# A change to a kernel

A Trainium2 kernel in Tile for eight cores. Each change is traced through the code before it is run; then its result is given, and at the end why.

## The inputs

From the reference program:

~~~python
kernel_name = 'mk_prb_d1_jaxref_r8_5d4ddb'
_drawn_inputs = setup_float32
def setup_float32(seed: int=0):
    np.random.seed(seed)
    _w = jnp.asarray
    def _L0_attn_setup():
        import jax, jax.numpy as jnp
        import numpy as np
        B, S, D = (2, 256, 128)
        H, DH = (16, 64)
        SCALE = DH ** (-0.5)
        key = jax.random.key(0)
        ks = jax.random.split(key, 5)
        def w(k, shape):
            return jax.random.normal(k, shape, dtype=jnp.float32) * 0.02
        return {'x': jax.random.normal(ks[0], (B, S, D), dtype=jnp.float32), 'Wq': w(ks[1], (D, H * DH)), 'Wk': w(ks[2], (D, H * DH)), 'Wv': w(ks[3], (D, H * DH)), 'Wo': w(ks[4], (H * DH, D)), 'bo': jnp.zeros((D,), dtype=jnp.float32)}
    _L0_attn_in = _L0_attn_setup()
    def _L0_ffn_setup():
        import jax, jax.numpy as jnp
        import numpy as np
        B, T, D, E = (4, 128, 128, 8)
        HD = 4 * D
        key = jax.random.key(0)
        k1, k2, k3, k4 = jax.random.split(key, 4)
        std = 0.5 * D ** (-0.5)
        bound = 3.0 ** 0.5 * std
        x = jax.random.normal(k1, (B, T, D), dtype=jnp.float32)
        router_w = jax.random.normal(k2, (E, D), dtype=jnp.float32) * 0.02
        expert_fc = jax.random.uniform(k3, (E, D, HD), dtype=jnp.float32, minval=-bound, maxval=bound)
        expert_proj = jax.random.normal(k4, (E, D, HD), dtype=jnp.float32) * 0.02
        return {'x': x, 'router_w': router_w, 'expert_fc': expert_fc, 'expert_proj': expert_proj}
    _L0_ffn_in = _L0_ffn_setup()
    _d = {'L0_attn_x': _L0_attn_in['x'], 'L0_attn_Wq': _L0_attn_in['Wq'], 'L0_attn_Wk': _L0_attn_in['Wk'], 'L0_attn_Wv': _L0_attn_in['Wv'], 'L0_attn_Wo': _L0_attn_in['Wo'], 'L0_attn_bo': _L0_attn_in['bo'], 'L0_ffn_router_w': _L0_ffn_in['router_w'], 'L0_ffn_expert_fc': _L0_ffn_in['expert_fc'], 'L0_ffn_expert_proj': _L0_ffn_in['expert_proj']}
    _x0 = _d['L0_attn_x']
    _d['L0_attn_x'] = jax.random.normal(jax.random.fold_in(jax.random.key(0), 1), (1, 2048, 128), dtype=_x0.dtype)
    del _x0
    return _d
def setup_float32(seed=0):
    import zlib
    import numpy as np
    out = dict(_drawn_inputs(seed))
    spreads = {'L0_attn_bo': (0.0, 0.316)}
    factors = {'L0_attn_Wq': 8.0, 'L0_attn_Wk': 8.0, 'L0_attn_Wv': 8.0, 'L0_attn_Wo': 8.0}
    for name, (base, spread) in spreads.items():
        noise = np.random.default_rng([zlib.crc32(name.encode()), seed]).standard_normal(out[name].shape)
        drawn = base * np.exp(spread * noise) if base else spread * noise
        out[name] = jnp.asarray(drawn.astype(out[name].dtype))
    for name, factor in factors.items():
        out[name] = (out[name] * factor).astype(out[name].dtype)
    return out
def setup_inputs():
    return {k: jnp.asarray(v).astype(jnp.bfloat16) for k, v in setup_float32(0).items()}
~~~

## The kernel

This version passes the check below.

~~~python
from contextlib import ExitStack
import concourse.bass as bass
from concourse import mybir
from concourse.masks import make_identity
BF = mybir.dt.bfloat16
F32 = mybir.dt.float32
ALU = mybir.AluOpType
ACTF = mybir.ActivationFunctionType
AX = mybir.AxisListType
ENG = mybir.EngineType
CORES = ("core_a", "core_b", "hbm")
GROUP = [list(range(8))]
LIMIT = 64.0
def input_shard_spec():
    return {
        "L0_attn_x": (None, CORES, None),
        "L0_attn_Wq": (None, CORES),
        "L0_attn_Wk": (None, CORES),
        "L0_attn_Wv": (None, CORES),
        "L0_ffn_expert_proj": (CORES, None, None),
    }
def sync_dep(tc, later, earlier, why):
    tc.add_manual_dep(later.ins, earlier.ins.name,
                      mybir.DependencyInfo(mybir.DependencyClass.Sync, mybir.DependencyReason.DATA), reason=why)
def kernel(tc, ins, outs):
    nc = tc.nc
    out = outs[0]
    x, wq, wk, wv = (ins["L0_attn_" + n] for n in ("x", "Wq", "Wk", "Wv"))
    wo, bo = ins["L0_attn_Wo"], ins["L0_attn_bo"]
    rw, fc, proj = (ins["L0_ffn_" + n] for n in ("router_w", "expert_fc", "expert_proj"))
    with tc.sbuf_pool(name="const", bufs=1) as cp, tc.sbuf_pool(name="work", bufs=2) as wp, \
            tc.sbuf_pool(name="pp", bufs=9) as pp, \
            tc.psum_pool(name="ps", bufs=2) as ps, tc.psum_pool(name="pb", bufs=2) as pb, tc.psum_pool(name="pa", bufs=1) as pa, \
            tc.manual_schedule(engines={ENG.PE, ENG.Activation, ENG.DVE, ENG.SP, ENG.Pool}), ExitStack() as stack:
        def C(shape, dt, name):
            return cp.tile(shape, dt, name=name)
        def S():
            return ps.tile([128, 2, 512], F32, name="S", tag="S")
        def B(dt=F32):
            return pb.tile([128, 512 if dt == F32 else 1024], dt, name="B", tag="B")
        exchange = []
        def gather(dst, src):
            cc, sems = exchange[-1]
            sem = next(sems)
            cc.wait_inc(sem, cc.remote_dma_broadcast_einops(dst, src, remote_sem=sem, repeat="R p f -> S p R f"), acquire=[dst])
        def alltoall(dst, src):
            cc, sems = exchange[-1]
            sem = next(sems)
            cc.wait_inc(sem, cc.remote_dma_broadcast_einops(dst, src, remote_sem=sem, rearrange="R p S f -> S p R f"),
                        acquire=[dst])
        xt = [C([128, 128], BF, f"xt{t}") for t in range(2)]
        wk_s, wq_s, wv_s = C([128, 128], BF, "wk_s"), C([128, 128], BF, "wq_s"), C([128, 128], BF, "wv_s")
        nc.sync.dma_start(out=xt[0][:], in_=x[0, 0:128])
        nc.gpsimd.dma_start(out=wk_s[:], in_=wk[:, :])
        nc.sync.dma_start(out=xt[1][:], in_=x[0, 128:256])
        nc.sync.dma_start(out=wq_s[:], in_=wq[:, :])
        nc.sync.dma_start(out=wv_s[:], in_=wv[:, :])
        rw_s = C([8, 128], BF, "rw_s")
        nc.sync.dma_start(out=rw_s[:], in_=rw[:, :])
        pj_s = C([128, 512], BF, "pj_s")
        nc.sync.dma_start(out=pj_s[:], in_=proj[0])
        eps = C([128, 1], F32, "eps")
        nc.vector.memset(eps[:], 1e-5)
        warm = wp.tile([128, 1], F32, name="warm")
        nc.scalar.activation(warm[:], eps[:], ACTF.Sqrt)
        acc = [pa.tile([128, 512], F32, name=f"acc{i}") for i in range(2)]
        zero = C([128, 512], BF, "zero")
        nc.vector.memset(zero[:], 0.0)
        def spin(n, w=512):
            for _ in range(n):
                nc.tensor.matmul(acc[1][:, 0:w], lhsT=zero[:, 0:128], rhs=zero[:, 0:w], start=True, stop=True)
        spin(6)
        ident = C([128, 128], BF, "ident")
        make_identity(nc, ident[:])
        ones = C([128, 128], BF, "ones")
        nc.gpsimd.memset(ones[:], 1.0)
        iota8 = C([128, 8], F32, "iota8")
        nc.gpsimd.iota(iota8[:], pattern=[[1, 8]], base=0, channel_multiplier=0,
                       allow_small_or_imprecise_dtypes=True)
        v1 = C([128, 16, 2, 65], BF, "v1")
        nc.gpsimd.memset(v1[:, :, :, 64:65], 1.0)
        xall = [C([128, 8, 32 * nb], BF, f"xall{g}") for g, nb in enumerate((1, 3, 4))]
        pjt = C([128, 8, 512], BF, "pjt")
        kT = C([128, 2048], BF, "kT")
        qT = C([128, 8, 256], BF, "qT")
        otr = [C([128, 8, 128], BF, f"otr{t}") for t in range(2)]
        yall = [C([128, 8, 128], BF, f"yall{t}") for t in range(2)]
        accf = C([128, 2, 128], F32, "accf")
        og = [C([128, 8, 128], BF, f"og{u}") for u in range(2)]
        rest = C([128, 2, 8, 32], BF, "rest")
        ksq, qsq = C([128, 2048], BF, "ksq"), C([128, 2048], BF, "qsq")
        big = C([128, 4], BF, "big")
        y7 = [C([128, 128], BF, f"y7{u}") for u in range(2)]
        bigs = C([128, 8, 4], BF, "bigs")
        heads = C([128, 2], BF, "heads")
        unsafe = C([1, 1], mybir.dt.int32, "unsafe")
        mask = C([128, 2, 8], F32, "mask")
        xown = C([128, 2, 128], BF, "xown")
        shared = xall + [pjt, otr[0], otr[1], yall[0], yall[1], og[0], og[1], rest, bigs]
        cc = stack.enter_context(tc.collective(replica_groups=GROUP, shared_outs=[t[:] for t in shared], sems=19))
        exchange.append((cc, iter(cc.sems)))
        mvs, sds, xtp, evac = [], [], [], []
        raw = ps.tile([128, 2, 1024], BF, name="raw", tag="S")
        for t in range(2):
            nc.tensor.transpose(raw[:, 0, t * 128:(t + 1) * 128], xt[t][:], ident[:])
        for t in range(2):
            st = wp.tile([128, 6], F32, name="st")
            mv = C([128, 2], F32, f"mv{t}")
            nc.vector.bn_stats(out=st[:], in_=xt[t][:])
            nc.vector.bn_aggr(out=mv[:], in_=st[:])
            sd = wp.tile([128, 1], F32, name="sd")
            nc.scalar.activation(sd[:], mv[:, 1:2], ACTF.Sqrt, bias=eps[:])
            sds.append(sd)
            mvs.append(mv)
        for t in range(2):
            rstd = wp.tile([128, 1], F32, name="rstd")
            nc.vector.reciprocal(rstd[:], sds[t][:])
            xn = wp.tile([128, 128], BF, name="xn")
            nc.vector.tensor_scalar(out=xn[:], in0=xt[t][:], scalar1=mvs[t][:, 0:1], scalar2=rstd[:],
                                    op0=ALU.subtract, op1=ALU.mult)
            xtp.append(B(BF))
            nc.tensor.transpose(xtp[t][:, 0:128], xn[:], ident[:])
        evac.append(nc.vector.tensor_copy(xown[:, 0], xtp[0][:, 0:128]))
        nc.tensor.transpose(raw[:, 0, 256:264], rw_s[:], ident[0:8, 0:8])
        evac.append(nc.vector.tensor_copy(xown[:, 1], xtp[1][:, 0:128]))
        nc.scalar.activation(warm[:], eps[:], ACTF.Exp)
        xraw = C([128, 264], BF, "xraw")
        nc.vector.tensor_copy(xraw[:], raw[:, 0, 0:264])
        bo_b = C([128, 128], BF, "bo_b")
        wo_s = C([128, 8, 128], BF, "wo_s")
        fc_s = [C([128, 2, 512], BF, f"fc_s{i}") for i in range(4)]
        late = [nc.sync.dma_start(out=fc_s[i][:], in_=fc[2 * i:2 * i + 2].rearrange("e d h -> d e h")) for i in range(4)]
        late.append(nc.sync.dma_start(out=bo_b[:], in_=bo[:].unsqueeze(0).broadcast_to([128, 128])))
        late.append(nc.sync.dma_start(out=wo_s[:], in_=wo.rearrange("(r p) d -> p r d", p=128)))
        for d in late:
            sync_dep(tc, d, evac[1], "the exchange of the tokens goes first on the DMA engines")
        for c in range(4):
            nc.tensor.matmul(acc[0][:, c * 128:(c + 1) * 128], lhsT=pj_s[:, c * 128:(c + 1) * 128], rhs=ident[:],
                             start=(c == 0), stop=True, skip_group_check=True)
        pjo = C([128, 512], BF, "pjo")
        nc.scalar.copy(pjo[:], acc[0][:])
        gather(xall[0][:], xown[:, 0, 0:32])
        gather(xall[1][:], xown[:, 0, 32:128])
        gather(xall[2][:], xown[:, 1])
        gather(pjt[:], pjo[:])
        nc.gpsimd.memset(heads[:], 0.0)
        nc.gpsimd.memset(heads[0:64, 0:1], 1.0)
        nc.gpsimd.memset(heads[64:128, 1:2], 1.0)
        lgs = C([128, 3, 8], F32, "lgs")
        def routing_mm():
            lg = B()
            for t in range(3):
                nc.tensor.matmul(lg[:, t * 8:t * 8 + 8], lhsT=xraw[:, t * 128:(t + 1) * 128] if t < 2 else ones[:],
                                 rhs=xraw[:, 256:264], start=(t == 0), stop=True, skip_group_check=True)
            nc.vector.tensor_copy(lgs[:].rearrange("p t e -> p (t e)"), lg[:, 0:24])
        mx8 = C([128, 2, 8], F32, "mx8")
        ix8 = C([128, 2, 8], mybir.dt.uint32, "ix8")
        ixf = C([128, 2], F32, "ixf")
        off = C([128, 2, 8], F32, "off")
        def routing_mean():
            for t in range(2):
                nc.gpsimd.tensor_scalar(out=off[:, t], in0=lgs[:, 2], scalar1=mvs[t][:, 0:1], scalar2=None, op0=ALU.mult)
            nc.gpsimd.tensor_tensor(lgs[:, 0:2], lgs[:, 0:2], off[:], op=ALU.subtract)
        def routing():
            for t in range(2):
                nc.vector.max(out=mx8[:, t], in_=lgs[:, t])
                nc.vector.max_index(out=ix8[:, t], in_max=mx8[:, t], in_values=lgs[:, t])
        def masks():
            nc.gpsimd.tensor_copy(ixf[:], ix8[:, :, 0])
            for t in range(2):
                nc.gpsimd.tensor_scalar(out=mask[:, t], in0=iota8[:], scalar1=ixf[:, t:t + 1], scalar2=None,
                                        op0=ALU.is_equal)
            for t in range(2):
                nc.gpsimd.tensor_tensor(accf[:, t], xt[t][:], bo_b[:], op=ALU.add)
        def square(dst, src):
            nc.gpsimd.tensor_tensor(dst, src, src, op=ALU.mult)
        def block(b):
            g, i = (0, 0) if b < 1 else (1, b - 1) if b < 4 else (2, b - 4)
            return xall[g][:, :, 32 * i:32 * i + 32]
        def keys(k, nk):
            g, i = (0, k) if k < 2 else (1, k - 2) if k < 8 else (2, k - 8)
            return xall[g][:].rearrange("p r f -> p (r f)")[:, i * 128:(i + nk) * 128]
        def q_mm(dst, j):
            nc.tensor.matmul(dst, lhsT=wq_s[:], rhs=block(j),
                             start=True, stop=True, skip_group_check=True)
        def q_one(j):
            s = B()
            q_mm(s[:, 0:256], j)
            nc.vector.tensor_copy(qT[:, j], s[:, 0:256])
        def q_two(j):
            s = B()
            q_mm(s[:, 0:256], j)
            q_mm(s[:, 256:512], j + 1)
            nc.vector.tensor_copy(qT[:, j:j + 2].rearrange("p j q -> p (j q)"), s[:])
        def k_mm(dst, k0, nk):
            nc.tensor.matmul(dst, lhsT=wk_s[:], rhs=keys(k0, nk), start=True, stop=True, skip_group_check=True)
        def k_copy(src, k0, nk):
            nc.vector.tensor_copy(kT[:, k0 * 128:(k0 + nk) * 128], src)
        def k_four(s, k0):
            k_mm(s[:], k0, 4)
            k_copy(s[:], k0, 4)
        def v_four(s, k0):
            for i in range(4):
                k = k0 + i
                nc.tensor.matmul(s[:, i * 128:(i + 1) * 128], lhsT=keys(k, 1), rhs=wv_s[:],
                                 start=(i == 0), stop=True, skip_group_check=True)
            nc.vector.tensor_copy(v1[:, k0:k0 + 4, :, 0:64], s[:].rearrange("p (k h d) -> p k h d", k=4, h=2))
        sS, pS, accs = {}, {}, {}
        def QK(n):
            j, kk = n // 8, n % 8
            s = sS[n] = S()
            ni, q0, nq = (2, 0, 256) if j < 7 else (4, 128 * (kk // 4), 128)
            for i in range(ni):
                k = (kk * 2 + i) if j < 7 else (kk % 4) * 4 + i
                for h in range(2):
                    hs = slice(64 * h, 64 * h + 64)
                    nc.tensor.matmul(s[:, h, i * nq:(i + 1) * nq], lhsT=kT[hs, k * 128:(k + 1) * 128],
                                     rhs=qT[hs, j, q0:q0 + nq], start=(i == 0), stop=True, skip_group_check=True)
        def EXP(n):
            p = pS[n] = pp.tile([128, 2, 512], BF, name="p")
            nc.scalar.activation(p[:], sS.pop(n)[:], ACTF.Exp, scale=0.125)
        def PV(n):
            j, kk = n // 8, n % 8
            p = pS.pop(n)
            if j == 7:
                for i in range(4):
                    k = (kk % 4) * 4 + i
                    for h in range(2):
                        nc.tensor.matmul(acc[kk // 4][:, h * 65:h * 65 + 65], lhsT=p[:, h, i * 128:(i + 1) * 128],
                                         rhs=v1[:, k, h, :], start=(k == 0 and h == 0), stop=(k == 15),
                                         skip_group_check=True)
                return
            for i in range(2):
                k = kk * 2 + i
                for h in range(2):
                    for u in range(2):
                        c = (h * 2 + u) * 65
                        for rb in range(2):
                            rs = slice(64 * rb, 64 * rb + 64)
                            nc.tensor.matmul(acc[rb][:, c:c + 65],
                                             lhsT=p[rs, h, i * 256 + u * 128:i * 256 + (u + 1) * 128],
                                             rhs=v1[rs, k, h, :],
                                             start=(k == 0 and h == 0 and u == 0), stop=(k == 15),
                                             skip_group_check=True)
        ons = {}
        def normalise(j):
            on = ons[j] = wp.tile([128, 2, 2, 64], BF, name="on")
            rl = wp.tile([128, 4, 1], F32, name="rl")
            half = wp.tile([128, 260], F32, name="half")
            nc.vector.tensor_copy(half[:], acc[0][:, 0:260])
            osum = wp.tile([128, 4, 65], F32, name="osum")
            nc.vector.tensor_tensor(osum[:].rearrange("p a b -> p (a b)"), acc[1][:, 0:260], half[:], op=ALU.add)
            nc.vector.reciprocal(rl[:], osum[:, :, 64:65])
            nc.vector.tensor_tensor(on[:].rearrange("p u h d -> p h u d"),
                                    osum[:, :, 0:64].rearrange("p (h u) d -> p h u d", h=2),
                                    rl[:].rearrange("p (h u) o -> p h u o", h=2).broadcast_to([128, 2, 2, 64]),
                                    op=ALU.mult)
        def normalise_last(u):
            on = wp.tile([128, 2, 64], BF, name="on7")
            ons[u] = on[:]
            rl = wp.tile([128, 2, 1], F32, name="rl7")
            src = acc[u][:, 0:130].rearrange("p (h d) -> p h d", d=65)
            nc.vector.reciprocal(rl[:], src[:, :, 64:65])
            nc.vector.tensor_tensor(on[:], src[:, :, 0:64], rl[:].broadcast_to([128, 2, 64]), op=ALU.mult)
        def send_last(u):
            s = B()
            nc.tensor.matmul(s[:, 0:128], lhsT=ons.pop(u).rearrange("p h d -> p (h d)"), rhs=ident[:], start=True, stop=True)
            ot = wp.tile([128, 128], BF, name="ot7")
            nc.vector.tensor_copy(ot[:], s[:, 0:128])
            gather(og[u][:], ot[:])
        hl = C([128, 2, 128], BF, "hl")
        def split():
            nc.vector.tensor_copy(hl[:, 0], accf[:, 1])
            nc.vector.tensor_tensor(hl[:, 1], accf[:, 1], hl[:, 0], op=ALU.subtract)
        def residual():
            s = B()
            for i in range(2):
                nc.tensor.matmul(s[:, 32 * i:32 * i + 32], lhsT=hl[:, i], rhs=ident[:, 96:128], start=(i == 0), stop=True,
                                 skip_group_check=True)
            rt = wp.tile([128, 64], BF, name="rt")
            nc.vector.tensor_copy(rt[:], s[:, 0:64])
            for i in range(2):
                gather(rest[:, i], rt[:, 32 * i:32 * i + 32])
        def output_last(u):
            s = B()
            for i in range(2):
                nc.tensor.matmul(s[:, 0:128], lhsT=rest[:, i, 4 * u:4 * u + 4].rearrange("p r f -> p (r f)"), rhs=ident[:],
                                 start=(i == 0), stop=False)
            for r in range(8):
                nc.tensor.matmul(s[:, 0:128], lhsT=og[u][:, r], rhs=wo_s[:, r], start=False, stop=(r == 7))
            y = y7[u]
            nc.vector.tensor_copy(y[:], s[:, 0:128])
            queue = nc.scalar if u == 0 else nc.sync
            queue.dma_start(out=out[0].rearrange("(r t p) d -> r t p d", t=2, p=128)[4 * u:4 * u + 4, 1, 96:128], in_=y[:])
        def norms(src, c):
            s = B()
            for i in range(16):
                nc.tensor.matmul(s[:, 2 * i:2 * i + 2], lhsT=src[:, i * 128:(i + 1) * 128], rhs=heads[:],
                                 start=(i == 0), stop=True, skip_group_check=True)
            nc.vector.tensor_reduce(out=big[:, c:c + 2], in_=s[:, 0:32].rearrange("p (i h) -> p h i", h=2), axis=AX.X, op=ALU.max)
        top = C([32, 1], BF, "top")
        def norms_max():
            s = B()
            nc.tensor.matmul(s[0:32, 0:128], lhsT=bigs[:].rearrange("p r c -> p (r c)"), rhs=ident[:], start=True, stop=True)
            nc.vector.tensor_reduce(out=top[:], in_=s[0:32, 0:128], axis=AX.X, op=ALU.max)
        def norms_flag():
            s = B()
            nc.tensor.matmul(s[0:1, 0:32], lhsT=top[:], rhs=ident[0:32, 0:32], start=True, stop=True)
            tops = wp.tile([1, 8, 4], F32, name="tops")
            nc.vector.tensor_copy(tops[:].rearrange("p r c -> p (r c)"), s[0:1, 0:32])
            nc.vector.tensor_tensor(tops[:, :, 0:2], tops[:, :, 0:2], tops[:, :, 2:4], op=ALU.mult)
            most = wp.tile([1, 1], F32, name="most")
            nc.vector.tensor_reduce(out=most[:], in_=tops[:, :, 0:2], axis=AX.XY, op=ALU.max)
            nc.vector.tensor_scalar(out=unsafe[:], in0=most[:], scalar1=float((8 * LIMIT) ** 2), scalar2=None, op0=ALU.is_gt)
        onall = C([128, 32, 64], BF, "onall")
        headf = C([128, 2], F32, "headf")
        def guarded():
            nc.vector.tensor_copy(headf[:], heads[:])
            with tc.For_i(0, 2) as h:
                mine = wp.tile([128, 1], F32, name="mine")
                nc.vector.tensor_copy(mine[:], headf[:, bass.ds(h, 1)])
                vh = wp.tile([128, 16, 64], BF, name="vh")
                nc.vector.tensor_copy(vh[:].rearrange("p k d -> p k () d"), v1[:, :, bass.ds(h, 1), 0:64])
                with tc.For_i(0, 16) as i:
                    qc = wp.tile([128, 128], BF, name="qc")
                    nc.vector.tensor_scalar(out=qc[:], in0=qT[:].rearrange("p j q -> p (j q)")[:, bass.ds(i * 128, 128)],
                                            scalar1=mine[:], scalar2=None, op0=ALU.mult)
                    ss = [S(), S()]
                    for c in range(4):
                        nc.tensor.matmul(ss[c // 2][:, c % 2], lhsT=qc[:], rhs=kT[:, c * 512:(c + 1) * 512], start=True, stop=True)
                    mx = wp.tile([128, 2], F32, name="mx")
                    for c in range(2):
                        nc.vector.tensor_reduce(out=mx[:, c:c + 1], in_=ss[c][:].rearrange("p b f -> p (b f)"), axis=AX.X, op=ALU.max)
                    nm = wp.tile([128, 1], F32, name="nm")
                    nc.vector.tensor_tensor(nm[:], mx[:, 0:1], mx[:, 1:2], op=ALU.max)
                    nc.vector.tensor_scalar_mul(nm[:], nm[:], -0.125)
                    pg = wp.tile([128, 2, 1024], BF, name="pg")
                    ls = wp.tile([128, 2], F32, name="ls")
                    for c in range(2):
                        nc.scalar.activation(pg[:, c], ss[c][:].rearrange("p b f -> p (b f)"), ACTF.Exp, bias=nm[:],
                                             scale=0.125, accum_out=ls[:, c:c + 1])
                    rg = wp.tile([128, 1], F32, name="rg")
                    nc.vector.tensor_tensor(rg[:], ls[:, 0:1], ls[:, 1:2], op=ALU.add)
                    nc.vector.reciprocal(rg[:], rg[:])
                    pt = wp.tile([128, 16, 128], BF, name="pt")
                    for c in range(2):
                        tp = B(BF)
                        for k in range(8):
                            nc.tensor.transpose(tp[:, k * 128:(k + 1) * 128], pg[:, c, k * 128:(k + 1) * 128], ident[:])
                        nc.vector.tensor_copy(pt[:, 8 * c:8 * c + 8].rearrange("p c f -> p (c f)"), tp[:])
                    for k in range(16):
                        nc.tensor.matmul(acc[0][:, 0:64], lhsT=pt[:, k], rhs=vh[:, k], start=(k == 0), stop=(k == 15))
                    nc.vector.tensor_scalar(out=onall[:, bass.ds(i * 2 + h, 1)].rearrange("p o d -> p (o d)"), in0=acc[0][:, 0:64],
                                            scalar1=rg[:], scalar2=None, op0=ALU.mult)
        hqs, hrs = {}, {}
        def expert_h(e, b):
            s = B()
            for c in range(2):
                nc.tensor.matmul(s[:, c * 256:(c + 1) * 256],
                                 lhsT=fc_s[e // 2][:, e % 2, (2 * b + c) * 128:(2 * b + c + 1) * 128],
                                 rhs=xown[:].rearrange("p t f -> p (t f)"), start=(c == 0), stop=True, skip_group_check=True)
            hr = pp.tile([128, 512], BF, name="hr", bufs=4)
            nc.vector.tensor_scalar_max(hr[:], s[:], 0.0)
            if b == 0:
                hqs[e] = wp.tile([128, 4, 256], BF, name="hq")
            nc.gpsimd.tensor_tensor(hqs[e][:, 2 * b:2 * b + 2].rearrange("p c f -> p (c f)"), hr[:], hr[:], op=ALU.mult)
        def expert_o(e):
            s = B()
            hq = hqs.pop(e)
            for t in range(2):
                for c in range(4):
                    nc.tensor.matmul(s[:, t * 128:(t + 1) * 128], lhsT=hq[:, c, t * 128:(t + 1) * 128],
                                     rhs=pjt[:, e, c * 128:(c + 1) * 128], start=(t == 0 and c == 0), stop=(c == 3),
                                     skip_group_check=True)
            for t in range(2):
                nc.vector.scalar_tensor_tensor(out=accf[:, t], in0=s[:, t * 128:(t + 1) * 128],
                                               scalar=mask[:, t, e:e + 1], in1=accf[:, t], op0=ALU.mult, op1=ALU.add)
        def send(j):
            on = ons.pop(j)
            ot = wp.tile([128, 8, 32], BF, name="ot")
            s = B()
            for u in range(2):
                nc.tensor.matmul(s[:, u * 128:(u + 1) * 128], lhsT=on[:, u].rearrange("p h d -> p (h d)"),
                                 rhs=ident[:], start=(u == 0), stop=True, skip_group_check=True)
            nc.vector.tensor_copy(ot[:].rearrange("p r f -> p (r f)"), s[:, 0:256])
            alltoall(otr[j // 4][:, :, 32 * (j % 4):32 * (j % 4) + 32], ot[:])
        def output(t, lo, hi):
            s = B()
            for r in range(8):
                nc.tensor.matmul(s[0:hi, 0:128], lhsT=otr[t][:, r, 0:hi], rhs=wo_s[:, r], start=(r == 0), stop=(r == 7))
            y = wp.tile([128, 128], BF, name="y")
            nc.vector.tensor_tensor(y[lo:hi], s[lo:hi, 0:128], accf[lo:hi, t], op=ALU.add)
            gather(yall[t][lo:hi], y[lo:hi])
            queue = nc.scalar if lo == 64 else nc.sync
            queue.dma_start(out=out[0].rearrange("(r t p) d -> t p r d", t=2, p=128)[t, lo:hi], in_=yall[t][lo:hi])
        s = B()
        q_mm(s[:, 0:256], 0)
        s1 = B()
        k_mm(s1[:, 0:256], 0, 2)
        nc.scalar.copy(qT[:, 0], s[:, 0:256])
        k_copy(s1[:, 0:256], 0, 2)
        k_mm(acc[0][:], 2, 4)
        k_mm(acc[1][:, 0:256], 6, 2)
        QK(0)
        k_copy(acc[0][:, 0:256], 2, 2)
        QK(1)
        k_copy(acc[0][:, 256:512], 4, 2)
        k_copy(acc[1][:, 0:256], 6, 2)
        events = {}
        def at(n, f, *a):
            events.setdefault(n, []).append(lambda: f(*a))
        at(0, lambda: k_four(B(), 8))
        at(1, lambda: k_four(B(), 12))
        at(2, lambda: v_four(acc[0], 0))
        at(2, lambda: v_four(acc[1], 4))
        at(3, lambda: v_four(B(), 8))
        at(3, lambda: v_four(B(), 12))
        at(4, q_one, 1)
        at(7, routing_mm)
        at(7, routing_mean)
        at(12, routing)
        at(12, masks)
        for i, n in enumerate((16, 17, 18, 19)):
            at(n, lambda i=i: square(ksq[:, i * 512:(i + 1) * 512], kT[:, i * 512:(i + 1) * 512]))
        for i, n in enumerate((26, 27, 33, 49)):
            at(n, lambda i=i: square(qsq[:, i * 512:(i + 1) * 512], qT[:, 2 * i:2 * i + 2].rearrange("p j q -> p (j q)")))
        for j in range(7):
            at(8 * j + 8, normalise, j)
            at(8 * j + 11, send, j)
        at(11, q_one, 2)
        at(17, q_one, 3)
        for e, n in enumerate((9, 13, 21, 23, 29, 37, 39, 45)):
            at(n, expert_h, e, 0)
            at(n, expert_h, e, 1)
        for e, n in enumerate((15, 17, 25, 31, 33, 41, 47, 49)):
            at(n, expert_o, e)
        at(31, q_two, 5)
        for n, j in ((15, 4), (47, 7)):
            at(n, q_one, j)
        at(35, norms, ksq, 0)
        at(51, norms, qsq, 2)
        at(51, lambda: gather(bigs[:], big[:]))
        at(51, split)
        at(53, residual)
        at(53, output, 0, 0, 128)
        at(55, output, 1, 0, 64)
        at(53, norms_max)
        at(55, norms_flag)
        at(60, normalise_last, 0)
        at(61, send_last, 0)
        pv_at = {0: 4, 1: 5, 2: 5, 3: 6, 4: 6, 5: 7, 6: 8, 7: 8}
        for n in range(9, 56, 2):
            pv_at[n - 1] = n + 1
        for j in range(1, 8):
            pv_at[8 * j] = 8 * j + 2
        for n in range(64 + 1):
            if 0 < n and n + 1 < 64:
                QK(n + 1)
            if n < 64:
                EXP(n)
            for i in range(64):
                if pv_at.get(i, i + 1) == n:
                    PV(i)
            for ev in events.get(n, ()):
                ev()
            if n == 60:
                flag = nc.values_load(unsafe[0:1, 0:1], min_val=0, max_val=1)
        normalise_last(1)
        send_last(1)
        output(1, 64, 96)
        output_last(0)
        output_last(1)
        stack.close()
        with tc.If(flag != 0):
            with tc.collective(replica_groups=GROUP, shared_outs=[t[:] for t in otr + yall + og], sems=11) as cc:
                exchange.append((cc, iter(cc.sems)))
                guarded()
                for j in range(7):
                    ons[j] = onall[:, 4 * j:4 * j + 4].rearrange("p (u h) d -> p u h d", u=2)
                    send(j)
                for u in range(2):
                    ons[u] = onall[:, 28 + 2 * u:30 + 2 * u]
                    send_last(u)
                output(0, 0, 128)
                output(1, 0, 96)
                output_last(0)
                output_last(1)
~~~

## The check

Each version is built for the chip and then run in the instruction-level simulator with its race detector on. The run must end, and the outputs must be finite and agree with the reference within bounds. A version can fail by a data race, a semaphore race, a deadlock, NaN or inf, wrong values, a read of memory that it has not written, or a refusal by the build. The simulator fills memory that was never written with NaN and refuses most reads of bytes that still belong to an earlier tile. Tile gives a tile its slot at its first write; tiles of one tag take their slots in the order in which the code first writes them, while other ready work may be reordered; a deadlock over slots is found when the kernel is built.

## Change 1, to the kernel above

~~~diff
--- before.py
+++ after.py
@@ -62,7 +62,7 @@
         eps = C([128, 1], F32, "eps")
         nc.vector.memset(eps[:], 1e-5)
         warm = wp.tile([128, 1], F32, name="warm")
-        nc.scalar.activation(warm[:], eps[:], ACTF.Sqrt)
+        nc.scalar.activation(warm[:], eps[:], ACTF.Exp)
         acc = [pa.tile([128, 512], F32, name=f"acc{i}") for i in range(2)]
         zero = C([128, 512], BF, "zero")
         nc.vector.memset(zero[:], 0.0)
@@ -99,7 +99,7 @@
         shared = xall + [pjt, otr[0], otr[1], yall[0], yall[1], og[0], og[1], rest, bigs]
         cc = stack.enter_context(tc.collective(replica_groups=GROUP, shared_outs=[t[:] for t in shared], sems=19))
         exchange.append((cc, iter(cc.sems)))
-        mvs, sds, xtp, evac = [], [], [], []
+        mvs, xtp, evac = [], [], []
         raw = ps.tile([128, 2, 1024], BF, name="raw", tag="S")
         for t in range(2):
             nc.tensor.transpose(raw[:, 0, t * 128:(t + 1) * 128], xt[t][:], ident[:])
@@ -108,13 +108,10 @@
             mv = C([128, 2], F32, f"mv{t}")
             nc.vector.bn_stats(out=st[:], in_=xt[t][:])
             nc.vector.bn_aggr(out=mv[:], in_=st[:])
-            sd = wp.tile([128, 1], F32, name="sd")
-            nc.scalar.activation(sd[:], mv[:, 1:2], ACTF.Sqrt, bias=eps[:])
-            sds.append(sd)
             mvs.append(mv)
         for t in range(2):
             rstd = wp.tile([128, 1], F32, name="rstd")
-            nc.vector.reciprocal(rstd[:], sds[t][:])
+            nc.gpsimd.tensor_scalar(out=rstd[:], in0=mvs[t][:, 1:2], scalar1=1e-5, scalar2=-0.5, op0=ALU.add, op1=ALU.pow)
             xn = wp.tile([128, 128], BF, name="xn")
             nc.vector.tensor_scalar(out=xn[:], in0=xt[t][:], scalar1=mvs[t][:, 0:1], scalar2=rstd[:],
                                     op0=ALU.subtract, op1=ALU.mult)
@@ -123,7 +120,6 @@
         evac.append(nc.vector.tensor_copy(xown[:, 0], xtp[0][:, 0:128]))
         nc.tensor.transpose(raw[:, 0, 256:264], rw_s[:], ident[0:8, 0:8])
         evac.append(nc.vector.tensor_copy(xown[:, 1], xtp[1][:, 0:128]))
-        nc.scalar.activation(warm[:], eps[:], ACTF.Exp)
         xraw = C([128, 264], BF, "xraw")
         nc.vector.tensor_copy(xraw[:], raw[:, 0, 0:264])
         bo_b = C([128, 128], BF, "bo_b")
@@ -394,9 +390,9 @@
             queue = nc.scalar if lo == 64 else nc.sync
             queue.dma_start(out=out[0].rearrange("(r t p) d -> t p r d", t=2, p=128)[t, lo:hi], in_=yall[t][lo:hi])
         s = B()
-        q_mm(s[:, 0:256], 0)
         s1 = B()
         k_mm(s1[:, 0:256], 0, 2)
+        q_mm(s[:, 0:256], 0)
         nc.scalar.copy(qT[:, 0], s[:, 0:256])
         k_copy(s1[:, 0:256], 0, 2)
         k_mm(acc[0][:], 2, 4)
~~~

### Trace

1. The diff, hunk by hunk.
 - Warm-up activation: `ACTF.Sqrt` becomes `ACTF.Exp`, on `warm` from `eps`, both [128,1] F32.
 - The list `sds` goes.
 - The tile `sd` (pool `wp`, tag sd, 2 slots) and its ScalarE Sqrt go.
 - `rstd` is now written by `nc.gpsimd.tensor_scalar` with add 1e-5, then pow -0.5, from `mvs[t][:, 1:2]`; the VectorE reciprocal goes.
 - The second warm-up, `nc.scalar.activation(warm[:], eps[:], ACTF.Exp)`, goes.
 - `q_mm(s[:, 0:256], 0)` moves behind `s1 = B()` and `k_mm(s1[:, 0:256], 0, 2)`; tag B of `pb`, 2 slots.

2. Warm-up. `nc.vector.memset(eps[:], 1e-5)` writes all of `eps` before the activation reads it. Exp(1e-5) is about 1.00001, finite. `warm` has no other reader. Table choice: the remaining activations are Exp and `nc.scalar.copy`; no Sqrt remains in the printed kernel, so the load of the Exp set simply moves to the start. Closed.

3. Removed names. Is `sds` or `sd` read elsewhere? The only readers were `sds.append(sd)` and `reciprocal(rstd[:], sds[t][:])`, both removed. `eps` remains used by the warm-up. Closed.

4. The new Pool instruction. Operands: `rstd` [128,1] F32 in SBUF, `mvs[t][:, 1:2]` [128,1] F32 in SBUF; GpSimd touches no PSUM here. `tensor_scalar` on gpsimd already occurs in `routing_mean` and `masks`, with one scalar. Are two float immediates and `ALU.pow` legal on Pool? The Trainium skill does not say anything of pow on this engine. The form of two ops is the ordinary form of the instruction, as VectorE's `xn` line shows; nothing printed refuses it, and this stays the residual risk of the build.

5. Value. bn_aggr gives mean in column 0 and variance in column 1: the removed line took `mv[:, 1:2]` with bias eps, then a reciprocal. The new one gives (var + 1e-5)^(-0.5), the same quantity. The x draws are standard normals, so var over 128 values is near 1, and the base is positive: no NaN. For var = 0.8 the result is 1.118 either way.

6. Ordering across engines. For t = 0, VectorE writes `mv0` by `bn_aggr`; Pool reads it; VectorE reads `rstd` as `scalar2` of `xn`. Under manual schedule, does the wait survive the change of engine? Tile follows each tile's accesses and emits semaphores; the old ScalarE crossing between `bn_aggr` and reciprocal rested on the same tracking, with no explicit wait. `rstd` tag has 2 slots and 2 tiles, so no reuse within the loop. Each Pool core reads its own partitions as written by VectorE, so the hazard between Q7 cores does not arise.

7. Pool queue position. What stands in front of the first new instruction? Among others, the `wk_s` DMA issue, `make_identity`, `ones`, `iota8`, and the memset of `v1[:, :, :, 64:65]`. All depend on nothing later. The collective is entered before, and its first gathers come after `xown`, later in code. No Pool work in front waits for `xn`. VectorE's order is stats 0, stats 1, xn 0, xn 1: xn 0 waits on Pool, Pool waits on stats 0. No cycle.

8. Reorder of the two products. Slots: xtp[0] takes slot 0 and xtp[1] slot 1 of tag B, freed by the copies into `xown`. Formerly first writes were s then s1; now `tile()` order is s, s1, while the first writes are s1 then s. A tile gets its slot at the first write, so s1 takes slot 0 and s slot 1. Both are free once `evac[0]` and `evac[1]` finish. Nothing requires s first.

9. Dependencies of the pair. `k_mm(.., 0, 2)` reads `keys(0,2)` = xall[0] columns 0 to 255; `q_mm(.., 0)` reads `block(0)` = xall[0][:, :, 0:32], 8 x 32 = 256 columns. Both wait for the first gather. `wk_s` and `wq_s` are loaded at the start. The PE writes two banks; ScalarE copies s, VectorE copies s1, in different banks. Each product starts with `start=True`, so stale bits are cleared in its own bank.

10. Later use of tag B. After this pair the next B is `k_four(B(), 8)` at n = 0, then n = 1. The first needs one of the two slots, held by s1 until `k_copy` on VectorE and by s until `scalar.copy`, and the second needs the other. ScalarE's copy precedes `EXP(0)` in its queue, and QK(0) needs both copies: s is released before any EXP. No wait runs backward.

11. SBUF: tag sd disappears, nothing grows. Semaphore count: gathers unchanged, so 19 `sems` still match.

12. Weighing. The riskiest new access is the Pool read of `mvs[t][:, 1:2]` and VectorE's read of `rstd`; step 6 closes both by tracked dependencies. The pow on Pool is the one unproven legality. The forecast is a version that builds, runs and agrees with the reference.

Verdict before the run: it passes the check (chance of passing: 88 in 100).

### Result

The version was refused by the build.

~~~text
AssertionError: tensor_scalar on nc.gpsimd: op0=add and op1=pow must each be one of bypass, add, subtract, mult, max, min, is_equal, is_gt, is_ge, is_le, is_lt, the Pool engine's TENSOR_SCALAR op set (neuron-cc: NCC_IXCG966 "Instruction engine check failed (Pool)"; a bit-vector op pair is a Vector-engine-only form there, NCC_IBIR766). not_equal and the bit-vector ops run on nc.vector.tensor_scalar; divide, pow, mod and abs_max on neither engine's tensor_scalar
~~~

## Trying a fix

The build names a `tensor_scalar` on `nc.gpsimd` with op0=add and op1=pow. The only such line is the change's new `rstd` line. Of its two ops, add is in the printed Pool set and pow is not; step 4 left that legality open. The other Pool uses, in `routing_mean` and `masks`, have mult and is_equal, both in the set, so no second line needs mending. Moving the line to VectorE is no cure, since the message excludes pow on both engines. This repair is to supply (var + 1e-5)^(-0.5) without pow and without bringing `ACTF.Sqrt` back. ScalarE can give it as exp(-0.5 * ln(var + 1e-5)). The Trainium skill's page on activation LUTs lists the set natural_log_exp_and_others, which holds both functions.

~~~diff
--- before.py
+++ after.py
@@ -112,5 +112,7 @@
         for t in range(2):
             rstd = wp.tile([128, 1], F32, name="rstd")
-            nc.gpsimd.tensor_scalar(out=rstd[:], in0=mvs[t][:, 1:2], scalar1=1e-5, scalar2=-0.5, op0=ALU.add, op1=ALU.pow)
+            lnv = wp.tile([128, 1], F32, name="lnv")
+            nc.scalar.activation(lnv[:], mvs[t][:, 1:2], ACTF.Ln, bias=eps[:])
+            nc.scalar.activation(rstd[:], lnv[:], ACTF.Exp, scale=-0.5)
             xn = wp.tile([128, 128], BF, name="xn")
             nc.vector.tensor_scalar(out=xn[:], in0=xt[t][:], scalar1=mvs[t][:, 0:1], scalar2=rstd[:],
~~~

No pow remains. The variance plus 1e-5 is positive, so the logarithm is finite; for 0.8 the result is 1.118 as before. `lnv` has 2 tiles in 2 slots of `wp` and takes the space that `sd` had. ScalarE waits only on `bn_aggr` results, which VectorE produces before either `xn`, so no cycle arises. The new risk is a refusal of `ACTF.Ln` or a fault hidden by this one, such as the swapped products; both look small. Chance of passing: 90 in 100.

The patched version passed the check.

The pass confirms that the build accepts `ACTF.Ln` and that the outputs agree; the patched version was not run on a chip. It cures the fault, giving up Pool as the place of this arithmetic: ScalarE again stands between `bn_aggr` and `xn`. "ScalarE waits only on `bn_aggr` results" is false: `bias=eps[:]` also needs the memset of `eps`. The swapped products were not tested alone.

## Why change 1 failed

The deciding rule is the build's own: both ops of a Pool `tensor_scalar` are held against that engine's op set. Before the change no line asked for a power, since a `Sqrt` activation and `nc.vector.reciprocal` gave `rstd`. The build refuses this version, so no program exists and nothing reaches a chip.

The trace in hindsight. Step 4 went wrong. It asked whether `ALU.pow` is legal on Pool, then closed with "nothing printed refuses it", which takes the absence of a rule for permission, and left it as a residual risk. Step 12 calls it the one unproven legality and still forecasts a version that builds, which is false. Step 4 also leaned on VectorE's `xn` line, whose ops are `subtract` and `mult`, and on Pool calls with one scalar; none of them supported pow. The exact op set is printed only in the message.

Step 2 says that the remaining activations are Exp and `nc.scalar.copy`, which holds for the failing version; the patched version adds Ln. Steps 6 and 7 place `rstd` on Pool, which the patched version no longer does. Steps 8 to 10, on the reordered products, describe lines that the patched version keeps. Its pass is consistent with them.

To carry over. When a change moves arithmetic to `nc.gpsimd.tensor_scalar`, check each of `op0` and `op1` against the Pool op set in the message; pow is outside it, and the message rules it out on VectorE's `tensor_scalar` too.
